# A change to a kernel

A Trainium2 kernel in raw Bass. Each change is traced through the code before it is run; then its result is given, and at the end why.

## The inputs

From the reference program:

~~~python
kernel_name = 'mk_audio_tower_d1_tok_audfeat512_r4_d92cd5'
~~~

The reference program's inputs, by name, type and shape:

~~~text
x: float32 [16, 750, 128]
L0_tok_W1: float32 [128, 512]
L0_tok_b1: float32 [512]
L0_tok_W2: float32 [512, 512]
L0_tok_b2: float32 [512]
L0_tok_W3: float32 [512, 1]
L0_tok_b3: float32 [1]
L0_attn_gamma: float32 [128]
L0_attn_beta: float32 [128]
L0_attn_wq1: float32 [512, 128]
L0_attn_wqd: float32 [512, 3]
L0_attn_wk1: float32 [512, 128]
L0_attn_wkd: float32 [512, 3]
L0_attn_wv1: float32 [512, 128]
L0_attn_wvd: float32 [512, 3]
L0_attn_wout: float32 [128, 512]
L0_ffn_gate_w: float32 [128, 16]
L0_ffn_w1: float32 [16, 128, 512]
L0_ffn_b1: float32 [16, 512]
L0_ffn_w2: float32 [16, 512, 128]
L0_ffn_b2: float32 [16, 128]
L0_ffn_sw1: float32 [128, 512]
L0_ffn_sb1: float32 [512]
L0_ffn_sw2: float32 [512, 128]
L0_ffn_sb2: float32 [128]
~~~

## The kernel

This version passes the check below. Parts that the changes do not touch are left out, as marked.

~~~python
import concourse.bass as bass
from concourse import mybir
from contextlib import ExitStack
F32 = mybir.dt.float32
F32R = mybir.dt.float32r
I32 = mybir.dt.int32
U32 = mybir.dt.uint32
BF16 = mybir.dt.bfloat16
ALU = mybir.AluOpType
ACT = mybir.ActivationFunctionType
AX_X = mybir.AxisListType.X
B, T, C = 16, 750, 128
N = T // 2
PT_ = 125
TT_, NT = T // PT_, N // PT_
D = 512
DC = D // 128
HEADS, DH = 8, 64
E = 16
TOK = B * N
CAP = TOK // E
NE = N + 1
# ... lines 23 to 28 stand in the diff
    if isinstance(value, int) and value <= 0:
        return
    eng.wait_ge(sem, value)
def wait_apart(eng, sem, value, passed):
    wait(eng, sem, value)
    if not isinstance(value, int):
        eng.sem_inc(passed, 1)
def cap(value, most):
    return min(value, most) if isinstance(value, int) else value
def valid(m):
    return not isinstance(m, int) or 0 <= m < B
def build(nc, x, tW1, tb1, tW2, tb2, tW3, tb3, gamma, beta, wq1, wqd, wk1, wkd, wv1, wvd, wout,
          gate_w, ew1, eb1, ew2, eb2, sw1, sb1, sw2, sb2, out):
    ctx = ExitStack()
    with ctx:
        ctx.enter_context(nc.allow_non_contiguous_dma(reason="short vectors, once"))
        def sb(name, shape, dt=F32):
            return ctx.enter_context(nc.sbuf_tensor(name, shape, dt))
        mid = ctx.enter_context(ExitStack())
        def sbm(name, shape, dt=F32):
            return mid.enter_context(nc.sbuf_tensor(name, shape, dt))
        def sem(name):
            return ctx.enter_context(nc.semaphore(name))
        z_dram = nc.dram_tensor("z_scratch", (2 * B, N), F32, kind="Internal").ap()
        table = nc.dram_tensor("token_table", (TOK, ROW), F32, kind="Internal").ap()
        table_b = table.rearrange("(b n) c -> b n c", n=N)
        bank = [ctx.enter_context(nc.psum_tensor(f"bank{i}", [128, 512], F32)) for i in range(8)]
        ident = sb("ident", [128, 128])
        gammac = sb("gammac", [128, 1])
        betac = sb("betac", [128, 1])
        sb1c = sb("sb1c", [128, DC])
        mhalf = sb("mhalf", [PT_, NT])
        probsT = sb("probsT", [128, 2 * N])
# ... lines 62 to 67 stand in the diff
        Hall = sb("Hall", [PT_, B, NT, C])
        sb2b = sb("sb2b", [PT_, C])
        SW2 = sb("SW2", [128, DC, 128])
        SW1 = sb("SW1", [128, D])
        qkd = sbm("qkd", [128, 2, DC, 3])
        vd = sbm("vd", [128, DC, 3])
        WQKT = sbm("WQKT", [128, 2, 2, D], F32R)
        WVT = sbm("WVT", [128, 2, D], F32R)
        WOT = sbm("WOT", [128, DC, 128])
        gate = sbm("gate", [128, E])
        nbias = sbm("nbias", [PT_, HEADS, N])
        grid0 = sbm("grid0", [PT_, N])
        grid1 = sbm("grid1", [PT_, N])
        csT = sbm("csT", [PT_, 2 * TT_, B])
        PASSES = ((0, 0), (0, 1), (1, 0))
        at = [0, DC * D, DC * D + 3 * D, DC * D + 4 * D]
        W2 = tTall[:, at[0]:at[1]].rearrange("p (k n) -> p k n", n=D)
        wraw = tTall[:, at[1]:at[2]].rearrange("p (n m d) -> p n m d", n=3, m=DC)
        woraw = tTall[:, at[2]:at[3]]
        out_rows = out.rearrange("b n c -> (b n) c")
        with ExitStack() as one:
            def sb_(name, shape, dt=F32):
                return one.enter_context(nc.sbuf_tensor(name, shape, dt))
            def sem(name):
                return one.enter_context(nc.semaphore(name))
            W1 = sb_("W1", [128, D])[:]
            W1hl = sb_("W1hl", [128, 2, D], F32R)
            W2hl = sb_("W2hl", [128, 2, DC, D], F32R)
            w3c = sb_("w3c", [128, DC])
            ones_k = sb_("ones_k", [128, 32])
            zacc = sb_("zacc", [128, 4, N])
            b1c = sb_("b1c", [128, DC])
            b2c = sb_("b2c", [128, DC])
            b3c = sb_("b3c", [B, 1])
            dist = sb_("dist", [PT_, N])
            zrow = sb_("zrow", [B, T])
            imp = sb_("imp", [B, T])
            isum = sb_("isum", [B, 2])
            ones_t = sb_("ones_t", [B, T])
            cs = sb_("cs", [B, T + 1])
            X = sb_("X", [PT_, 2, TT_, C])
# ... lines 109 to 113 left out
            diff = sb_("diff", [128, 128], I32)
# ... lines 115 to 122 left out
            s_sm = sem("s_same_expert_steps")
# ... lines 124 to 150 left out
            def _(sp):
# ... lines 152 to 156 left out
                sp.dma_start(b3c[:], tb3.rearrange("(o n) -> o n", o=1).broadcast_to([B, 1])).then_inc(s_w, 16)
                for n, w in enumerate((wq1, wk1, wv1)):
                    sp.dma_start(wraw[:, n], w.rearrange("(m p) d -> p m d", p=128)).then_inc(s_w2, 16)
                for n, w in enumerate((wqd, wkd)):
# ... lines 161 to 169 left out
                sp.dma_start(sb2b[:], sb2.rearrange("(o n) -> o n", o=1).broadcast_to([PT_, C])).then_inc(s_w2, 16)
# ... lines 171 to 190 left out
            def _(pool):
# ... lines 192 to 206 left out
                for h, slope in enumerate(slopes(HEADS)):
                    nc.gpsimd.tensor_scalar(nbias[:, h], dist[:], slope, None, ALU.mult).then_inc(s_pool, 1)
                    pool.wait_ge(s_pool, 9 + 2 * h)
                    nc.gpsimd.affine_select(out=nbias[:, h], in_=nbias[:, h], compare_op=ALU.is_ge, fill=MASKED,
                                            base=N - PT_, pattern=[[-1, N]], channel_multiplier=1).then_inc(s_pool, 1)
                nc.gpsimd.iota(diff[:], pattern=[[-1, 128]], base=128, channel_multiplier=1).then_inc(s_sm, 1)
                pool.wait_ge(s_sm, 3)
                nc.gpsimd.affine_select(out=before[:], in_=same[:], compare_op=ALU.is_gt, fill=0.0, base=0,
                                        pattern=[[1, 128]], channel_multiplier=-1).then_inc(s_bf, 1)
                pool.wait_ge(s_w2, 16 * OTHER_W)
                nc.gpsimd.tensor_scalar(qkd[:, 0], qkd[:, 0], -(DH ** -0.5), None, ALU.mult).then_inc(s_prep, 1)
            @block.tensor
            def _(pe):
                def layer1(g, p):
                    pe.wait_ge(s_xt, 2 * g + 2)
                    for m in range(DC):
                        wait(pe, s_g1, 4 * g + (m == DC - 1))
                        for n, (a, b) in enumerate(PASSES):
# ... lines 225 to 227 left out
                def layer2(g, p, ms):
                    pe.wait_ge(s_hs, 4 * g + 4)
                    for m in ms:
                        wait(pe, s_g2, 4 * g + m - 1)
                        for k in range(DC):
                            for n, (a, b) in enumerate(PASSES):
# ... lines 234 to 319 left out
            def _(dve):
# ... lines 321 to 347 left out
                    dve.wait_ge(s_setup, 4 + n)
                    nc.vector.tensor_tensor(W2hl[:, 1, :, half], W2[:, :, half], W2hl[:, 0, :, half],
                                            ALU.subtract).then_inc(s_ws, 1)
                dve.wait_ge(s_w2l, 16)
                split_w2(0)
                split_h(0, 0)
                dve.wait_ge(s_w, 16 * TOK_W)
                nc.vector.memset(ones_k[:], 1.0).then_inc(s_w3, 1)
                def weigh(g, s, i):
                    p = s % 2
                    for c in range(DC):
                        dve.wait_ge(s_g2, 4 * g + c + 1)
                        if c == 0:
                            wait(dve, s_z, i)
                            nc.vector.tensor_scalar(zacc[:, s], h2[:, p, 0], w3c[:, 0:1], None,
                                                    ALU.mult).then_inc(s_za, 1)
                        else:
                            dve.wait_ge(s_za, 4 * g + c)
                            nc.vector.scalar_tensor_tensor(out=zacc[:, s], in0=h2[:, p, c], scalar=w3c[:, c:c + 1],
                                                           in1=zacc[:, s], op0=ALU.mult, op1=ALU.add).then_inc(s_za, 1)
                def copy_z(i):
                    dve.wait_ge(s_z, i + 1)
                    wait(dve, s_zs, 16 * i)
                    nc.vector.tensor_copy(zsb[:], bank[6][:, :N]).then_inc(s_zc, 1)
                def two_batches(i):
                    for s in range(4):
                        g, p = 4 * i + s, s % 2
                        split_x(g + 1, 1 - p)
                        if isinstance(g, int) and g == 0:
                            split_w2(1)
                        if not isinstance(g, int) or g > 0:
                            weigh(g - 1, (s - 1) % 4, i if s else i - 1)
                        if s == 2 and not (isinstance(i, int) and i == 0):
                            copy_z(i - 1)
                        split_h(g + 1, 1 - p)
                two_batches(0)
                dve.wait_ge(s_sm, 1)
# ... lines 385 to 390 stand in the diff
                copy_z(B // 2 - 1)
                dve.wait_ge(s_sig, 1)
                nc.vector.tensor_scalar(imp[:], imp[:], TEMP, None, ALU.add).then_inc(s_zsum, 1)
                dve.wait_ge(s_zsum, 1)
                nc.vector.reduce_sum(isum[:, 0:1], imp[:], AX_X).then_inc(s_zsum, 1)
                dve.wait_ge(s_zsum, 2)
                nc.vector.reciprocal(isum[:, 1:2], isum[:, 0:1]).then_inc(s_zsum, 1)
                dve.wait_ge(s_zsum, 3)
                nc.vector.tensor_scalar(imp[:], imp[:], isum[:, 1:2], float(N), ALU.mult, ALU.mult).then_inc(s_zsum, 1)
                dve.wait_ge(s_zsum, 4)
                dve.wait_ge(s_pool, 8)
                nc.vector.tensor_tensor_scan(cs[:, 1:T + 1], ones_t[:], imp[:], 0.0, ALU.mult,
                                             ALU.add).then_inc(s_zsum, 1)
                dve.wait_ge(s_cp, 1)
                nc.vector.tensor_copy(csT[:].rearrange("p k b -> p (k b)"), bank[4][:PT_, :2 * TT_ * B])
        with ExitStack() as two:
            def sb_(name, shape, dt=F32):
                return two.enter_context(nc.sbuf_tensor(name, shape, dt))
            def sem(name):
                return two.enter_context(nc.semaphore(name))
            FIRST, LAST = -3, B + 1
            XPAD = N + 2
            XE = XPAD + 1
            SEG = (N, N + PT_, 0)
            LN = 7
            PW = 2 * N + 3
            TW = N + PT_
            X2 = sb_("X2", [PT_, 2, TT_, C])
            csb = sb_("csb", [PT_, 2 * TT_])
            cellmax = sb_("cellmax", [PT_, 2, N])
            overlap = sb_("overlap", [PT_, 2, N])
            Wt = sb_("Wt", [PT_, TT_, N])
            lnstat = sb_("lnstat", [PT_, NT, 6])
            lnmv = sb_("lnmv", [PT_, NT, 2])
            lnve = sb_("lnve", [PT_, NT])
            lnr = sb_("lnr", [PT_, NT])
            gstat = sb_("gstat", [PT_, NT, 6])
# ... lines 428 to 506 left out
            block = two.enter_context(nc.Block())
# ... lines 508 to 513 left out
            def _(sp):
                def body(b, u):
# ... lines 516 to 520 left out
                    if valid(m):
# ... lines 522 to 525 left out
                        sp.dma_start(probsT[m // 2 * E:(m // 2 + 1) * E, m % 2 * N:(m % 2 + 1) * N], pTs[:]
# ... lines 527 to 543 left out
            def _(pe):
# ... lines 545 to 556 left out
                def transpose_probs(b, c, q):
# ... lines 558 to 560 left out
                    for half, blocks in enumerate((((0, 0), (1, 0), (2, 0)), ((1, 1), (2, 1), (2, 2)))):
                        wait(pe, (s_pt0, s_pt1)[half], 2 * n + q)
                        for k, (i, j) in enumerate(blocks):
# ... lines 564 to 588 left out
                def project_qk(m, c, u):
                    pe.wait_ge(s_xt, m + 1)
                    for n, g in enumerate((G0, G1)):
# ... lines 592 to 599 left out
                        for n_, (a, x_) in enumerate(PASSES):
# ... lines 601 to 603 left out
                def project_v(m, c, u):
                    pe.wait_ge(s_qk, 8 * m + 2 * c + 1)
                    for n_, (a, x_) in enumerate(PASSES):
# ... lines 607 to 697 left out
                for n, (src, _) in enumerate(split_weights + [(woraw.rearrange("p (m d) -> p m d", m=DC), WOT)]):
# ... lines 699 to 703 left out
            def _(act):
                def exps(b, c, part):
                    n, r = 4 * b + c, c % 2
                    for k, (i, q) in enumerate(ORDER[part]):
                        w = (i + 1) * PT_
                        act.wait_ge(s_s, 6 * n + 2 * part + k + 1)
                        nc.scalar.activation(P[:, 2 * r + q, SEG[i]:SEG[i] + w], P[:, 2 * r + q, SEG[i]:SEG[i] + w],
                                             ACT.Exp, bias=nmax[:, 2 * r + q, i:i + 1], scale=-1.0,
                                             accum_out=psum_[:, r, i, q:q + 1]).then_inc(s_ex, 1)
                def copy_probs(b, c, q):
                    n, r = 4 * b + c, c % 2
                    wait(act, s_o, n - 1)
                    for half, w in enumerate((TW if q else N, TW)):
# ... lines 717 to 725 left out
                def body(b, u):
                    for h in range(HEADS):
# ... lines 728 to 777 left out
                        if isinstance(b, int) and (b, h) == (-2, 0):
                            for n, (_, dst) in enumerate(split_weights):
# ... lines 780 to 786 left out
            def _(pool):
# ... lines 788 to 792 left out
                def rsqrt(ve, r, mv, grow_, eps, s, n):
                    nc.gpsimd.tensor_scalar(ve[:], mv[:, :, 1], grow_, eps, ALU.mult, ALU.add).then_inc(s, 1)
                    pool.wait_ge(s, n + 1)
                    nc.gpsimd.tensor_tensor(r[:], ve[:], mhalf[:], ALU.pow).then_inc(s, 1)
                def ln_apply(dst, m, mv, r, s, n):
                    nc.gpsimd.tensor_tensor(dst[:, :, 0:C], Hall[:, m], mv[:, :, 0:1].broadcast_to([PT_, NT, C]),
                                            ALU.subtract).then_inc(s, 1)
                    pool.wait_ge(s, n + 3)
                    nc.gpsimd.tensor_tensor(dst[:, :, 0:C], dst[:, :, 0:C],
                                            r[:, :, None].broadcast_to([PT_, NT, C]), ALU.mult).then_inc(s, 1)
# ... lines 803 to 826 left out
            def _(dve):
# ... lines 828 to 833 left out
                def biased_max(b, c, part):
# ... lines 835 to 838 left out
                    for i, q in ORDER[part]:
                        w, at = (i + 1) * PT_, 0 if i else 2 * PT_
                        nc.vector.tensor_tensor_reduce(
                            out=P[:, 2 * r + q, SEG[i]:SEG[i] + w], in0=bS[q][:PT_, at:at + w],
                            in1=nbias[:, 2 * c + q, (2 - i) * PT_:N], scale=1.0, scalar=MASKED, op0=ALU.add,
                            op1=ALU.min, accum_out=nmax[:, 2 * r + q, i:i + 1]).then_inc(s_s, 1)
                def body(b, u):
                    for h in range(HEADS):
                        c, part = h // 2, h % 2
                        if isinstance(b, int) and (b, h) == (-2, 0):
                            for n, (_, dst) in enumerate(split_weights):
# ... lines 850 to 853 left out
                        if part == 1 and valid(m):
# ... lines 855 to 857 left out
                            nc.vector.tensor_tensor(OT[:, d].rearrange("p (t i) -> p t i", i=PT_),
                                                    bO[:, :N].rearrange("p (t i) -> p t i", i=PT_),
                                                    PT[:, d % 2, 1:4, N:TW], ALU.mult).then_inc(s_o, 1)
# ... lines 861 to 863 left out
                        if part == 1 and valid(m):
                            n = 4 * m + d
                            dve.wait_ge(s_vt0, n + 1)
                            nc.vector.scalar_tensor_tensor(out=tap1[:, 2], in0=G0[:, 1:N + 1], scalar=vd[:, d, 1:2],
                                                           in1=tap0[:, 2], op0=ALU.mult, op1=ALU.add
# ... lines 869 to 871 left out
                            nc.vector.scalar_tensor_tensor(out=VT[:], in0=G0[:, 2:N + 2], scalar=vd[:, d, 2:3],
                                                           in1=tap1[:, 2], op0=ALU.mult, op1=ALU.add
                                                           ).then_inc(s_vt, 1)
                        m, d = pair_before(b, c, 1)
                        if part == 0 and valid(m):
# ... lines 877 to 880 left out
                            nc.vector.tensor_copy(precw[:, d % 2], prec[:, d % 2, :, :, None].broadcast_to(
# ... lines 882 to 884 left out
                        if p in (0, 2, 4, 6) and valid(m):
                            for q in range(2):
# ... lines 887 to 889 left out
                                nc.vector.scalar_tensor_tensor(out=tap1[:, q], in0=ps[:, 1:N + 1],
                                                               scalar=qkd[:, q, d, 1:2], in1=tap0[:, q],
                                                               op0=ALU.mult, op1=ALU.add).then_inc(s_t1, 1)
                                dve.wait_ge(s_t1, n + 1)
                                wait(dve, s_sp, 8 * (m - 1) + 2 * d + 2)
                                nc.vector.scalar_tensor_tensor(out=QK[:, q, d], in0=ps[:, 2:N + 2],
                                                               scalar=qkd[:, q, d, 2:3], in1=tap1[:, q],
                                                               op0=ALU.mult, op1=ALU.add).then_inc(s_qk, 1)
                        if h == 0 and valid(b - 2):
                            m = b - 2
                            dve.wait_ge(s_le, m + 1)
                            nc.vector.reduce_sum(lsum[:], lg[:], AX_X).then_inc(s_lf, 1)
# ... lines 902 to 904 left out
                            nc.vector.tensor_tensor(row[:, :, C:ROW], lg[:],
                                                    lrec[:, :, None].broadcast_to([PT_, NT, E]),
                                                    ALU.mult).then_inc(s_lf, 1)
# ... lines 908 to 925 left out
                            nc.vector.tensor_tensor(xnThl[:, u, 1, 2:XPAD], xnT[:], xnThl[:, u, 0, 2:XPAD],
                                                    ALU.subtract).then_inc(s_xt, 1)
                        if h == 1 and valid(b - 2):
                            m = b - 2
                            dve.wait_ge(s_pp, m + 1)
                            wait(dve, s_ps, 16 * m)
                            nc.vector.tensor_copy(pTs[:], G1[:E, :N]).then_inc(s_pc, 1)
                        if h == 1 and valid(b + 3):
                            m = b + 3
                            wait(dve, s_wt, 6 * m)
                            nc.vector.tensor_copy(csb[:], csT[:, :, m]).then_inc(s_csb, 1)
                        if h == 3 and valid(b - 1):
                            m, base = b - 1, LN * (b - 1)
                            dve.wait_ge(s_wo, m + 1)
                            wait(dve, s_gp, 4 * m)
                            nc.vector.tensor_tensor(Hall[:, m], Hall[:, m],
                                                    G2[:PT_, :NT * C].rearrange("p (t c) -> p t c", c=C),
                                                    ALU.add).then_inc(s_g, 1)
                            wait_apart(dve, s_g, base + 1, s_on[0])
                            ln_stats(lambda t: Hall[:, m, t], gstat, gmv, s_g, base + 1)
                        if h == 7 and valid(b - 1):
                            m = b - 1
                            dve.wait_ge(s_lp, m + 1)
                            nc.vector.reduce_max(lmax[:], G1[:PT_, :NT * E].rearrange("p (t e) -> p t e", e=E),
                                                 AX_X).then_inc(s_lm, 1)
                            dve.wait_ge(s_lm, 2 * m + 1)
                            nc.vector.tensor_tensor(lg[:], G1[:PT_, :NT * E].rearrange("p (t e) -> p t e", e=E),
                                                    lmax[:, :, None].broadcast_to([PT_, NT, E]),
                                                    ALU.subtract).then_inc(s_lm, 1)
                bodies(dve, body)
        mid.close()
        EW1 = sb("EW1", [128, 2, D])
        EW2 = sb("EW2", [128, 2, DC, C])
        EB1 = sb("EB1", [128, 2, DC])
        EB2 = sb("EB2", [PT_, 2, C])
        with ExitStack() as three:
            def sb_(name, shape, dt=F32):
# ... lines 963 to 970 stand in the diff
            NSUB = 5
            SLOT = PT_ // NSUB
            NA = CAP // SLOT
            AW = 16
            COLS = TILES * PAIRS * E
            GE = 8
            NG = E // GE
            ROUND = 1.5 * 2.0 ** 23
            HALF = COLS // 2
            HOT_HALF = 3 + NA + SLOT
            HOT = 2 * HOT_HALF
            HOT_LISTS = HOT + NG + 1
# ... lines 983 to 994 stand in the diff
            ties = sb_("ties", [128, 2 * N])
            room = sb_("room", [128, 2])
            chosen = sb_("chosen", [128, 2 * N])
            place = sb_("place", [128, 2 * N])
            ones_r = sb_("ones_r", [128, 2 * N])
            quot = sb_("quot", [PT_, COLS])
            fa = sb_("fa", [PT_, COLS], BF16)
            fb = sb_("fb", [PT_, COLS], BF16)
            pidx = sb_("pidx", [PT_, 1])
            hotA = sb_("hotA", [PT_, COLS // GE, AW, GE], BF16)
            hotB = sb_("hotB", [PT_, SLOT, COLS], BF16)
            diagi = sb_("diagi", [128, GE], I32)
            diag = sb_("diag", [128, GE])
            picked = sb_("picked", [128, NG, SLOT, GE])
            lists = sb_("lists", [128, NG, SLOT])
            listT = sb_("listT", [SLOT, NG, AW, GE])
            spread = sb_("spread", [SLOT, 2 * PT_ - SLOT])
            slots = sb_("slots", [128, N])
            ends = sb_("ends", [128, TILES])
            passed = sb_("passed", [128, N])
            tile_of = sb_("tile_of", [128, E])
            ids = [[sb_(f"ids{r}_{k}", [PT_, 1], U32) for k in range(NT)] for r in range(RING)]
            tok = sb_("tok", [PT_, RING, NT, ROW])
            tokT = sb_("tokT", [128, 2, N])
            hE = sb_("hE", [128, 2, DC, N])
            score = sb_("score", [PT_, 2, NT])
            yE = sb_("yE", [PT_, 2, NT, C])
            CHOSEN_B, LIST_B, SMALL_B, IDX_B = (bank[0], bank[1]), (bank[3], bank[4]), bank[5], bank[1]
            SH_B, SY_B = (bank[6], bank[7]), bank[2]
            H_BANKS, TOK_B, Y_B = (0, 1, 3, 4), bank[5], (bank[2], bank[6])
            s_c = sem("s_pool_consts2")
            s_i = sem("s_dve_consts2")
            s_h = sem("s_shared_h_in_psum")
            s_hr = sem("s_shared_h_ready")
            s_y = sem("s_shared_y_in_psum")
            s_yc = sem("s_shared_y_copied")
            s_yr = sem("s_shared_sum_ready")
            s_out = [sem(f"s_shared_stored{u}") for u in range(RS)]
            s_hb = sem("s_shared_bias_added")
            s_n = sem("s_count_ready")
            s_tot = sem("s_total_in_psum")
            s_thr = sem("s_threshold_steps")
# ... lines 1037 to 1054 left out
            block = three.enter_context(nc.Block())
# ... lines 1056 to 1062 left out
            def load_expert(eng, e, u):
# ... lines 1064 to 1066 left out
                eng.dma_start(EB2[:, u], eb2[e].rearrange("(o n) -> o n", o=1).broadcast_to([PT_, C])
# ... lines 1068 to 1081 left out
            def _(pool):
# ... lines 1083 to 1094 left out
                def add_bias(b):
                    nc.gpsimd.tensor_tensor(Hall[:, b], Hall[:, b], sb2b[:, None, :].broadcast_to([PT_, NT, C]),
                                            ALU.add).then_inc(s_hb, 1)
                def add_shared(b):
                    pool.wait_ge(s_yc, b + 1)
                    pool.wait_ge(s_hb, b + 1)
                    nc.gpsimd.tensor_tensor(oS[:, b % RS], oS[:, b % RS], Hall[:, b], ALU.add).then_inc(s_yr, 1)
# ... lines 1102 to 1107 left out
                def scatter(e, r):
                    pool.wait_ge(s_ys, NT * (e + 1))
                    wait_apart(pool, s_sc, 16 * NT * e, s_on[1])
                    for k in range(NT):
                        nc.gpsimd.indirect_dma_start(
                            out=out_rows, out_offset=bass.IndirectOffsetOnAxis(ap=ids[r][k][:, 0:1], axis=0),
                            in_=yE[:, r % 2, k], in_offset=None, compute_op=ALU.add,
# ... lines 1115 to 1122 left out
                    add_shared(b)
                for b in range(B - RS, B):
                    pool.wait_ge(s_out[b % RS], 16 * (b // RS + 1))
                def turn(i):
                    for r in range(RING):
                        e = RING * i + r
                        scatter(e, r)
                        if exists(e + AHEAD):
                            gather(e + AHEAD, (r + AHEAD) % RING)
                turns(pool, turn)
                pool.wait_ge(s_sc, 16 * NT * E)
                for r in range(RING):
                    pool.wait_ge(s_ga[r], 16 * NT * (E // RING))
            @block.tensor
            def _(pe):
                def shared(n):
                    turn, q = n // 4, n % 4
                    if q < 2 and turn < B:
                        b = turn
                        for m in (2 * q, 2 * q + 1):
                            wait(pe, s_hr, 4 * b + m - 1)
                            nc.tensor.matmul(SH_B[m % 2][:, :N], SW1[:, m * 128:(m + 1) * 128],
                                             tTall[:, b * N:(b + 1) * N], start=True, stop=True).then_inc(s_h, 1)
                    if q >= 2 and turn > 0:
                        b = turn - 1
                        if q == 2:
                            pe.wait_ge(s_hr, 4 * b + 4)
                            wait(pe, s_yc, b)
                        for i in range(6 * (q - 2), 6 * (q - 1)):
                            t, k = i // DC, i % DC
                            last = nc.tensor.matmul(SY_B[:PT_, t * C:(t + 1) * C],
                                                    hS[:, b % 2, k, t * PT_:(t + 1) * PT_], SW2[:, k],
                                                    start=(k == 0), stop=(k == DC - 1))
                        if q == 3:
                            last.then_inc(s_y, 1)
                def shared_units(first, end):
                    for n in range(first, end):
# ... lines 1160 to 1167 stand in the diff
                pe.wait_ge(s_sel, 2)
                nc.tensor.matmul(SMALL_B[:, 2:3], same[:], cnt[:, 1:2], start=True, stop=True)
                nc.tensor.matmul(SMALL_B[:, 3:4], before[:], cnt[:, 2:3], start=True, stop=True).then_inc(s_m, 1)
                shared_units(done + 1, done + 4)
                pe.wait_ge(s_sel, 8)
                nc.tensor.matmul(SMALL_B[:, 4:5], before[:], place[:, 2 * N - 1:2 * N], start=True,
                                 stop=True).then_inc(s_m, 1)
                pe.wait_ge(s_sel, 9)
                for j in range(TILES):
                    last = nc.tensor.transpose(CHOSEN_B[j // 3][:PT_, (j % 3) * 128:(j % 3 + 1) * 128],
                                               chosen[:, j * PT_:(j + 1) * PT_], ident[:])
                last.then_inc(s_m, 1)
                shared_units(done + 4, done + 10)
                hotA2 = hotA[:].rearrange("p c a e -> p (c a e)")
                def collect(j, first, final):
                    for pair in range(PAIRS):
                        for g in range(NG):
                            c0 = j * PAIRS * E + pair * E + g * GE
                            last = nc.tensor.matmul(LIST_B[g][:, 0:SLOT * GE], hotA2[:, c0 * AW:(c0 + GE) * AW],
                                                    hotB[:, :, c0:c0 + GE], start=first and pair == 0,
                                                    stop=final and pair == PAIRS - 1)
                    return last
                pe.wait_ge(s_hot, HOT_HALF)
                pe.wait_ge(s_c, 3)
                for j in range(TILES // 2):
                    collect(j, j == 0, False)
                shared_units(done + 10, done + 13)
                pe.wait_ge(s_hot, HOT)
                for j in range(TILES // 2, TILES):
                    last = collect(j, False, j == TILES - 1)
                last.then_inc(s_m, 1)
                pe.wait_ge(s_hot, HOT_LISTS)
                for g in range(NG):
                    last = nc.tensor.transpose(SMALL_B[:SLOT, 8 + g * 128:8 + (g + 1) * 128], lists[:, g], ident[:])
# ... lines 1202 to 1208 stand in the diff
                    nc.tensor.matmul(IDX_B[:PT_, :NT * E], spread[:, at:at + PT_],
                                     listT[:, :, a:NA:NSUB].rearrange("b g k e -> b k g e"),
                                     start=(a == 0), stop=False)
                for k in range(NT):
                    last = nc.tensor.matmul(IDX_B[:PT_, k * E:(k + 1) * E], passed[:, k * PT_:(k + 1) * PT_],
                                            tile_of[:], start=False, stop=(k == NT - 1))
                last.then_inc(s_m, 1)
                shared_units(done + 13, UNITS)
                def transpose_tokens(e, r, turn):
                    pe.wait_ge(s_ga[r], 16 * NT * (turn + 1))
                    wait(pe, s_tc, e)
                    for k in range(NT):
                        last = nc.tensor.transpose(TOK_B[:, k * PT_:(k + 1) * PT_], tok[:, r, k, 0:C],
                                                   ident[:PT_, :PT_])
                    last.then_inc(s_tp, 1)
                def turn(i):
                    for r in range(RING):
                        e, u = RING * i + r, r % 2
                        pe.wait_ge(s_ew[u], 16 * 4 * (2 * i + r // 2 + 1))
                        pe.wait_ge(s_tc, e + 1)
                        for m in range(DC):
                            nc.tensor.matmul(bank[H_BANKS[m]][:, :N], EW1[:, u, m * 128:(m + 1) * 128], tokT[:, u],
                                             start=True, stop=True).then_inc(s_eh, 1)
                        if exists(e + 1):
                            transpose_tokens(e + 1, (r + 1) % RING, i + (r == RING - 1))
                        pe.wait_ge(s_ehr, 4 * e + 4)
                        wait(pe, s_yb, e - 1)
                        for t in range(NT):
                            for k in range(DC):
                                last = nc.tensor.matmul(Y_B[u][:PT_, t * C:(t + 1) * C],
                                                        hE[:, u, k, t * PT_:(t + 1) * PT_], EW2[:, u, k],
                                                        start=(k == 0), stop=(k == DC - 1))
                        last.then_inc(s_ey, 1)
                transpose_tokens(0, 0, 0)
                pe.wait_ge(s_idx, 1)
                pe.wait_ge(s_yc, B)
                turns(pe, turn)
            @block.scalar
            def _(act):
                def gelu_shared(b):
                    u = b % 2
                    for m in range(DC):
                        act.wait_ge(s_h, 4 * b + m + 1)
                        if m == 0:
                            wait(act, s_y, b - 1)
                        nc.scalar.activation(hS[:, u, m], SH_B[m % 2][:, :N], ACT.Gelu_apprx_tanh,
                                             bias=sb1c[:, m:m + 1]).then_inc(s_hr, 1)
                def copy_shared(b):
                    act.wait_ge(s_y, b + 1)
                    wait(act, s_out[b % RS], 16 * (b // RS))
                    nc.scalar.copy(oS[:, b % RS], SY_B[:PT_, :NT * C].rearrange("p (t c) -> p t c", c=C)
                                   ).then_inc(s_yc, 1)
                for b in range(B + 1):
                    if b < B:
                        gelu_shared(b)
                    if b > 0:
                        copy_shared(b - 1)
                def turn(i):
                    for r in range(RING):
                        e, u = RING * i + r, r % 2
                        for m in range(DC):
                            act.wait_ge(s_eh, 4 * e + m + 1)
                            nc.scalar.activation(hE[:, u, m], bank[H_BANKS[m]][:, :N], ACT.Gelu_apprx_tanh,
                                                 bias=EB1[:, u, m:m + 1]).then_inc(s_ehr, 1)
# ... lines 1273 to 1304 stand in the diff
                                        accum_out=cnt[:, 2:3]).then_inc(s_sel, 1)
                dve.wait_ge(s_sel, 2)
                dve.wait_ge(s_c, 1)
                nc.vector.tensor_tensor_scan(ties[:], ones_r[:], tied[:], 0.0, ALU.mult, ALU.add).then_inc(s_sel, 1)
                dve.wait_ge(s_m, 1)
                nc.vector.tensor_scalar(room[:, 0:1], SMALL_B[:, 2:3], -1.0, float(CAP), ALU.mult,
                                        ALU.add).then_inc(s_sel, 1)
                dve.wait_ge(s_sel, 4)
                nc.vector.tensor_tensor(room[:, 1:2], room[:, 0:1], SMALL_B[:, 3:4], ALU.subtract).then_inc(s_sel, 1)
                dve.wait_ge(s_sel, 5)
                nc.vector.scalar_tensor_tensor(out=ties[:], in0=ties[:], scalar=room[:, 1:2], in1=tied[:],
                                               op0=ALU.is_le, op1=ALU.mult).then_inc(s_sel, 1)
                dve.wait_ge(s_sel, 6)
                nc.vector.tensor_tensor(chosen[:], over[:], ties[:], ALU.add).then_inc(s_sel, 1)
                dve.wait_ge(s_sel, 7)
                nc.vector.tensor_tensor_scan(place[:], ones_r[:], chosen[:], 0.0, ALU.mult, ALU.add).then_inc(s_sel, 1)
                dve.wait_ge(s_sel, 8)
                dve.wait_ge(s_m, 2)
                nc.vector.scalar_tensor_tensor(out=chosen[:], in0=place[:], scalar=SMALL_B[:, 4:5], in1=chosen[:],
                                               op0=ALU.add, op1=ALU.mult).then_inc(s_sel, 1)
                nc.vector.tensor_scalar(ends[:], place[:, PT_ - 1::PT_], SMALL_B[:, 4:5], None,
                                        ALU.add).then_inc(s_end, 1)
                dve.wait_ge(s_m, 3)
                dve.wait_ge(s_c, 2)
                for n in range(2):
                    half = slice(n * HALF, (n + 1) * HALF)
                    nc.vector.tensor_scalar(quot[:, half], CHOSEN_B[n][:PT_, :HALF], 1.0 / SLOT,
                                            -(1.0 + SLOT // 2) / SLOT, ALU.mult, ALU.add).then_inc(s_hot, 1)
                    dve.wait_ge(s_hot, HOT_HALF * n + 1)
                    nc.vector.tensor_scalar(fa[:, half], quot[:, half], ROUND, -ROUND, ALU.add,
                                            ALU.add).then_inc(s_hot, 1)
                    dve.wait_ge(s_hot, HOT_HALF * n + 2)
                    nc.vector.scalar_tensor_tensor(out=fb[:, half], in0=fa[:, half], scalar=-float(SLOT),
                                                   in1=CHOSEN_B[n][:PT_, :HALF], op0=ALU.mult,
                                                   op1=ALU.add).then_inc(s_hot, 1)
                    for a in range(NA):
                        nc.vector.tensor_scalar(hotA[:, n * HALF // GE:(n + 1) * HALF // GE, a], fa[:, half].rearrange("p (c e) -> p c e", e=GE),
                                                float(a), pidx[:, 0:1], ALU.is_equal, ALU.mult).then_inc(s_hot, 1)
                    dve.wait_ge(s_hot, HOT_HALF * n + 3)
                    for b in range(SLOT):
                        nc.vector.tensor_scalar(hotB[:, b, half], fb[:, half], float(b + 1), None,
                                                ALU.is_equal).then_inc(s_hot, 1)
# ... lines 1347 to 1353 stand in the diff
                    if j == 0:
                        nc.vector.tensor_scalar(passed[:], slots[:], ends[:, 0:1], None, ALU.is_ge).then_inc(s_end, 1)
# ... lines 1356 to 1362 stand in the diff
                        "p (b e) -> p b e", e=GE), diag[:, None, :].broadcast_to([128, SLOT, GE]),
                        ALU.mult).then_inc(s_hot, 1)
                dve.wait_ge(s_hot, HOT_LISTS - 1)
                nc.vector.reduce_sum(lists[:].rearrange("p g b -> p (g b)"),
                                     picked[:].rearrange("p g b e -> p (g b) e"), AX_X).then_inc(s_hot, 1)
                dve.wait_ge(s_m, 5)
                nc.vector.tensor_copy(listT[:].rearrange("b g a e -> b (g a e)"), SMALL_B[:SLOT, 8:8 + E * AW]
                                      ).then_inc(s_hot, 1)
                dve.wait_ge(s_m, 6)
                nc.vector.tensor_copy(idx[:].rearrange("p e k -> p k e"), IDX_B[:PT_, :NT * E].rearrange(
                    "p (k e) -> p k e", e=E)).then_inc(s_idx, 1)
                def take_ids(e, r):
                    for k in range(NT):
                        last = nc.vector.tensor_copy(ids[r][k][:], idx[:, e, k:k + 1])
                    last.then_inc(s_id, 1)
                def take_tokens(e, r):
                    dve.wait_ge(s_tp, e + 1)
                    nc.vector.tensor_copy(tokT[:, r % 2], TOK_B[:, :N]).then_inc(s_tc, 1)
                    wait(dve, s_ys, NT * (e - 1))
                    nc.vector.tensor_copy(score[:, r % 2], tok[:, r, :, bass.ds(C + e, 1)].rearrange(
                        "p k o -> p (k o)")).then_inc(s_scr, 1)
                def turn(i):
                    for r in range(RING):
                        e, u = RING * i + r, r % 2
                        if exists(e + 1):
                            take_tokens(e + 1, (r + 1) % RING)
                        dve.wait_ge(s_ey, e + 1)
                        dve.wait_ge(s_scr, e + 1)
                        wait(dve, s_sc, 16 * NT * (e - 1))
                        nc.vector.tensor_tensor(yE[:, u], Y_B[u][:PT_, :NT * C].rearrange(
                            "p (t c) -> p t c", c=C), EB2[:, u, None, :].broadcast_to([PT_, NT, C]),
                            ALU.add).then_inc(s_yb, 1)
                        dve.wait_ge(s_yb, e + 1)
                        for k in range(NT):
                            nc.vector.tensor_scalar(yE[:, u, k], yE[:, u, k], score[:, u, k:k + 1], None,
                                                    ALU.mult).then_inc(s_ys, 1)
                        if exists(e + AHEAD):
                            wait(dve, s_sc, 16 * NT * e)
# ... lines 1401 to 1411 left out
def kernel(**inputs):
# ... lines 1413 to 1422 left out
    for i, (shape, dtype) in enumerate(_OUTS):
# ... lines 1424 to 1429 left out
~~~

## The check

Each version is built for the chip and then run in the instruction-level simulator with its race detector on. The run must end, and the outputs must be finite and agree with the reference within bounds. A version can fail by a data race, a semaphore race, a deadlock, NaN or inf, wrong values, a read of memory that it has not written, or a refusal by the build. The simulator fills memory that was never written with NaN and refuses most reads of bytes that still belong to an earlier tile.

## Change 1, to the kernel above

~~~diff
--- before.py
+++ after.py
@@ -23,6 +23,7 @@
 ROW = C + E
 TEMP, EPS = 1e-5, 1e-5
 MASKED = 3.4028234663852886e38
+BITS = 30
 def slopes(heads):
     return [2.0 ** (-8.0 * (h + 1) / heads) for h in range(heads)]
 def wait(eng, sem, value):
@@ -62,6 +63,7 @@
         idx = sb("idx", [PT_, E, NT], U32)
         thr = sb("thr", [128, 1], I32)
         cnt = sb("cnt", [128, 4])
+        tries = sb("tries", [128, BITS // 2, 3], I32)
         same = sb("same", [128, 128])
         before = sb("before", [128, 128])
         tTall = sb("tTall", [128, TOK])
@@ -385,6 +387,9 @@
                 nc.vector.tensor_scalar(diff[:], diff[:], E - 1, None, ALU.bitwise_and).then_inc(s_sm, 1)
                 dve.wait_ge(s_sm, 2)
                 nc.vector.tensor_scalar(same[:], diff[:], 0.0, None, ALU.is_equal).then_inc(s_sm, 1)
+                for n in range(BITS // 2):
+                    for k in range(3):
+                        nc.vector.memset(tries[:, n, k:k + 1], (k + 1) << (BITS - 2 - 2 * n)).then_inc(s_sm, 1)
                 with dve.Fori(1, B // 2) as i:
                     two_batches(i)
                 weigh(2 * B - 1, 3, B // 2 - 1)
@@ -963,8 +968,7 @@
                 return three.enter_context(nc.sbuf_tensor(name, shape, dt))
             def sem(name):
                 return three.enter_context(nc.semaphore(name))
-            TOPBIT = 29
-            STEPS = TOPBIT + 1
+            STEPS = BITS // 2
             RS = 3
             TILES = T // PT_
             PAIRS = B // 2
@@ -983,12 +987,12 @@
             AHEAD = 3
             RING = 4
             UNITS = 4 * (B + 1)
-            STEP_UNITS = [(k + 1) * 46 // STEPS for k in range(STEPS)]
+            STEP_UNITS = [(k + 1) * 45 // STEPS for k in range(STEPS)]
             SHARED_BEFORE = 13
             hS = sb_("hS", [128, 2, DC, N])
             oS = sb_("oS", [PT_, RS, NT, C])
-            step = sb_("step", [128, 2], I32)
-            cand = sb_("cand", [128, 1], I32)
+            reached = sb_("reached", [128, 3])
+            cand = sb_("cand", [128, 3], I32)
             grow = sb_("grow", [128, 1], I32)
             over = sb_("over", [128, 2 * N])
             tied = sb_("tied", [128, 2 * N])
@@ -1160,8 +1164,8 @@
                         shared(n)
                 done = 0
                 for k in range(STEPS):
-                    pe.wait_ge(s_n, k + 1)
-                    nc.tensor.matmul(SMALL_B[:, 0:1], same[:], cnt[:, 0:1], start=True, stop=True).then_inc(s_tot, 1)
+                    pe.wait_ge(s_n, 3 * k + 3)
+                    nc.tensor.matmul(SMALL_B[:, 8:11], same[:], cnt[:, 0:3], start=True, stop=True).then_inc(s_tot, 1)
                     shared_units(done, STEP_UNITS[k])
                     done = STEP_UNITS[k]
                 shared_units(done, done + 1)
@@ -1202,7 +1206,7 @@
                 last.then_inc(s_m, 1)
                 pe.wait_ge(s_hot, HOT_LISTS + 1)
                 pe.wait_ge(s_c, 7)
-                pe.wait_ge(s_i, 3)
+                pe.wait_ge(s_i, 4)
                 pe.wait_ge(s_end, TILES + 1)
                 for a in range(NSUB):
                     at = PT_ - SLOT - a * SLOT
@@ -1273,32 +1277,32 @@
                 turns(act, turn)
             @block.vector
             def _(dve):
-                def count(n):
-                    nc.vector.tensor_scalar(over[:], probsT[:], cand[:, 0:1].bitcast(F32), 0.0, ALU.is_ge, ALU.add,
-                                            accum_out=cnt[:, 0:1]).then_inc(s_n, 1)
-                def decide(n, k):
+                def count():
+                    for k in range(3):
+                        nc.vector.tensor_scalar(over[:], probsT[:], cand[:, k:k + 1].bitcast(F32), 0.0, ALU.is_ge,
+                                                ALU.add, accum_out=cnt[:, k:k + 1]).then_inc(s_n, 1)
+                def decide(n):
                     dve.wait_ge(s_tot, n + 1)
-                    nc.vector.scalar_tensor_tensor(out=grow[:], in0=SMALL_B[:, 0:1], scalar=float(CAP),
-                                                   in1=step[:, k:k + 1], op0=ALU.is_ge, op1=ALU.mult).then_inc(s_thr, 1)
+                    nc.vector.tensor_scalar(reached[:], SMALL_B[:, 8:11], float(CAP), float(1 << (BITS - 2 - 2 * n)),
+                                            ALU.is_ge, ALU.mult).then_inc(s_thr, 1)
                     dve.wait_ge(s_thr, 4 * n + 1)
-                    nc.vector.scalar_tensor_tensor(out=cand[:], in0=grow[:], scalar=thr[:, 0:1],
-                                                   in1=step[:, 1 - k:2 - k], op0=ALU.bitwise_or,
-                                                   op1=ALU.bitwise_or).then_inc(s_thr, 1)
+                    with nc.allow_low_precision(reason="a sum of three equal powers of two or zeros, exact"):
+                        nc.vector.reduce_sum(grow[:], reached[:], AX_X).then_inc(s_thr, 1)
+                    dve.wait_ge(s_thr, 4 * n + 2)
                     if n < STEPS - 1:
-                        dve.wait_ge(s_thr, 4 * n + 2)
-                        count(n + 1)
+                        nc.vector.scalar_tensor_tensor(out=cand[:], in0=tries[:, n + 1], scalar=thr[:, 0:1],
+                                                       in1=grow[:, 0:1].broadcast_to([128, 3]), op0=ALU.bitwise_or,
+                                                       op1=ALU.bitwise_or).then_inc(s_thr, 1)
+                        dve.wait_ge(s_thr, 4 * n + 3)
+                        count()
                     nc.vector.tensor_tensor(thr[:], thr[:], grow[:], ALU.bitwise_or).then_inc(s_thr, 1)
-                    nc.vector.tensor_scalar(step[:, k:k + 1], step[:, 1 - k:2 - k], 1, None,
-                                            ALU.logical_shift_right).then_inc(s_thr, 1)
-                    dve.wait_ge(s_thr, 4 * n + 4)
+                    dve.wait_ge(s_thr, 4 * n + (4 if n < STEPS - 1 else 3))
                 nc.vector.memset(thr[:], 0).then_inc(s_i, 1)
-                nc.vector.memset(cand[:], 1 << TOPBIT).then_inc(s_i, 1)
-                nc.vector.memset(step[:, 0:1], 1 << TOPBIT).then_inc(s_i, 1)
-                nc.vector.memset(step[:, 1:2], 1 << (TOPBIT - 1)).then_inc(s_i, 1)
-                dve.wait_ge(s_i, 4)
-                count(0)
+                nc.vector.tensor_copy(cand[:], tries[:, 0]).then_inc(s_i, 1)
+                dve.wait_ge(s_i, 2)
+                count()
                 for n in range(STEPS):
-                    decide(n, n % 2)
+                    decide(n)
                 nc.vector.tensor_scalar(over[:], probsT[:], thr[:, 0:1].bitcast(F32), 0.0, ALU.is_gt, ALU.add,
                                         accum_out=cnt[:, 1:2]).then_inc(s_sel, 1)
                 nc.vector.tensor_scalar(tied[:], probsT[:], thr[:, 0:1].bitcast(F32), 0.0, ALU.is_equal, ALU.add,
@@ -1347,7 +1351,7 @@
                 dve.wait_ge(s_c, 5)
                 nc.vector.tensor_scalar(diagi[:], diagi[:], GE - 1, None, ALU.bitwise_and).then_inc(s_i, 1)
                 nc.vector.tensor_scalar(tile_of[:], same[:, 0:E], float(PT_), None, ALU.mult).then_inc(s_i, 1)
-                dve.wait_ge(s_i, 5)
+                dve.wait_ge(s_i, 3)
                 nc.vector.tensor_scalar(diag[:], diagi[:], 0.0, None, ALU.is_equal).then_inc(s_i, 1)
                 for j in range(TILES):
                     dve.wait_ge(s_end, j + 1)
@@ -1356,7 +1360,7 @@
                     else:
                         nc.vector.scalar_tensor_tensor(out=passed[:], in0=slots[:], scalar=ends[:, j:j + 1],
                                                        in1=passed[:], op0=ALU.is_ge, op1=ALU.add).then_inc(s_end, 1)
-                dve.wait_ge(s_i, 7)
+                dve.wait_ge(s_i, 5)
                 dve.wait_ge(s_m, 4)
                 for g in range(NG):
                     nc.vector.tensor_tensor(picked[:, g], LIST_B[g][:, :SLOT * GE].rearrange(
~~~

### Trace

1. The hunks in order.
 - `BITS = 30` is added. `tries` [128,15,3] I32 joins the kernel-wide tensors.
 - In the first block, 45 `memset`s fill `tries`, each incrementing `s_sm`.
 - `STEPS` goes from 30 to 15, and `TOPBIT` is gone.
 - `STEP_UNITS` uses 45, `step` is removed, `reached` [128,3] F32 is added, and `cand` grows to three columns.
 - PE waits `s_n` at 3k+3 and writes `SMALL_B[:, 8:11]` from `cnt[:, 0:3]`.
 - PE's `s_i` wait goes from 3 to 4.
 - `count`, `decide` and the setup are rewritten around `over`, `cnt`, `grow`, `thr`, `s_thr`, `s_i`.
 - DVE's `s_i` waits go from 5 to 3 and from 7 to 5.

2. `tries` fill. For n=0 the values are 1<<28, 2<<28, 3<<28. For n=7 the shift is 14, and for n=14 it is 0, giving 1, 2, 3. The largest, 0x30000000, is below 2^31, and each is a two-bit number, exact in fp32. All 15×3 columns are written. Every row is read later as `tries[:, 0]` or `tries[:, n + 1]` up to row 14, in the third block, after the first has ended. No read of an unwritten column arises.

3. Can the extra `s_sm` increments satisfy a wait early? The printed order is pool's iota (1), `bitwise_and` after wait 1 (2), `is_equal` after wait 2 (3), then the memsets (4 to 48). Pool waits at 3 for `same`. A memset would have to finish before `is_equal` to spoil this; the Trainium skill calls VectorE's queue strict FIFO and says the next op does not start until the pipe empties, so the third increment is `is_equal`'s. The old `s_i` pair `diagi` and `tile_of`, with a wait on the first count alone, has the same shape. The count is sound.

4. `s_n` and PE. `count()` gives three increments. Before step 0 the value is 3, matching 3·0+3; at k=7 it is 24; at k=14 it is 45, from one initial call and 14 calls under `n < STEPS - 1`. Each matmul increments `s_tot` once, and `decide(n)` waits n+1. The last wait is 15 against 15 increments, so no hang starts here.

5. `s_thr` by hand.
 - n=0: `reached` 1, `reduce_sum` 2, `cand` 3, `thr` 4. The waits are 1, 2, 3, 4.
 - n=7: the base is 28, with waits 29, 30, 31, 32.
 - n=14: the base is 56; `reached` 57, sum 58, `thr` 59. The final wait is 4·14+3=59.
 No wait exceeds its supply. The RAW pairs are covered: `reached` to sum, `grow` to `cand`, `cand` to `count`, and `thr` to the next `cand`. The final `thr` is waited for before `over` and `tied` are computed.

6. `s_i`. `thr` memset 1, `cand` copy 2, wait 2. Then `diagi` is 3, `tile_of` 4, `diag` 5. The wait at 3 means `diagi` has finished, the one at 5 means `diag` has, and PE's 4 means `tile_of` has. Each renumbered wait names its producer.

7. Do the three back-to-back `count` instructions race on `over`? All three write `over[:]` with no wait between them, and nobody reads these interim contents. They are on one VectorE queue; the skill's FIFO plus the start-to-start drain keeps their writes in sequence. Its warning concerns a later read of a fresh result, and no instruction in the trio reads `over` or the previous accumulator. The accumulators go to different `cnt` columns. The next write of `over` by `is_gt` follows `s_tot` 15, which follows `s_n` 45. How the detector treats same-engine write after write is not shown, so a small doubt remains, although nothing printed makes it a failure.

8. Cross-engine reuse of `cnt` and `cand`. PE reads `cnt[:, 0:3]` in matmul n; DVE rewrites it only after `s_tot` n+1. Columns 1 and 2 now hold candidate counts and are overwritten by the `is_gt` and `is_equal` accumulators, again after `s_tot` 15. `cand` is rewritten after the counts that read it, through the same chain. PE then waits `s_sel` 2 before reading columns 1 and 2.

9. PSUM bank 5. Matmul n+1 writes `SMALL_B[:, 8:11]` after `s_n`, whose counts follow the `s_thr` wait on `reached`, so DVE's read is over. Columns 2, 3 and 4 are written after the search. The transposes into column 8 onward come after `HOT_LISTS`, later still. With `start=True` each search matmul stands alone, so cleared bits harm nothing. `reached` has one PSUM input, which is legal.

10. Is the arithmetic right? Totals are non-increasing in the candidate, so the number of candidates with total ≥ `CAP` is the two-bit digit. `reached` holds 2^shift or 0, and the sum is 0 to 3 times 2^shift. At shift 28 that is at most 805306368, exact in fp32 and in I32 range. `thr | grow` sets disjoint bits. The old search tried bits 29 to 0 under the same test; 15 digits cover the same 30. The values agree.

11. Operand legality. The `bitwise_or` pair uses I32 for `tries`, `thr` and `grow`; the skill has raw-bit mode exact on 32-bit lanes with unconverted 4-byte pointer scalars. `grow` is broadcast to [128,3] with a zero step, in shape with `tries[:, n + 1]`. The fp32-to-I32 `reduce_sum` stands inside `nc.allow_low_precision`. All operands start at partition 0. `tensor_copy` of `tries[:, 0]` is exact for these values.

12. Schedule of shared units. `STEP_UNITS[k]` is 3(k+1): 3, 24 at k=7, 45 at the end, then up to 58 before the index copy and 68 = `UNITS` after. If pool does `SHARED_BEFORE` = 13 adds first, it needs `s_yc` 13, whose unit is 4·13+3=55, below 58. The old bound was 59. Pool's own lines are left out, but the printed margin holds.

13. Space. `tries` adds 180 bytes, `reached` and `cand` 20, and `step` frees 8 per partition. The growth is small, and the total cannot be formed.

14. Weighing. No certain fault appears in steps 2 to 13. The riskiest access is the unordered trio of writes to `over`, closed by the single in-order queue and by `s_tot` before any reuse. The forecast is a run that ends with the reference's values.

Verdict before the run: it passes the check (chance of passing: 84 in 100).

### Result

The version failed with a data race.

~~~text
RaceCondition: Single-core race (core 0)
WRITE(over) without proper synchronization with prior op WRITE(over) which is DVE instruction #2194, but this WRITE is only synchronized with DVE instructions through #2193.
Prior Instruction I-14274 : DVE TensorScalarPtr wait:S[s_dve_consts2]>=2 out=[dt.float32@over_set:[[750, 128], [1, 750]], dt.float32@cnt_set:[[4, 128], [1, 1]]] in=[dt.float32@probsT_set:[[750, 128], [1, 750]], dt.float32@cand_set:[[3, 128], [1, 1]], 0] op0=AluOpType.is_ge reverse0=False op1=AluOpType.add reverse1=False apply_transpose=False is_tensor_scalar_addr=False is_scalar_tensor_tensor=False is_tensor_tensor_scan=False negate_second_output=False  update:S[s_count_ready]++1
Current Instruction I-14275 : DVE TensorScalarPtr out=[dt.float32@over_set:[[750, 128], [1, 750]], dt.float32@cnt_set+1:[[4, 128], [1, 1]]] in=[dt.float32@probsT_set:[[750, 128], [1, 750]], dt.float32@cand_set+1:[[3, 128], [1, 1]], 0] op0=AluOpType.is_ge reverse0=False op1=AluOpType.add reverse1=False apply_transpose=False is_tensor_scalar_addr=False is_scalar_tensor_tensor=False is_tensor_tensor_scan=False negate_second_output=False  update:S[s_count_ready]++1
~~~

## Trying a fix

The message names two DVE writes of `over`. I-14274, which waits `s_dve_consts2` >= 2 and accumulates in `cnt` column 0, is DVE instruction #2194. I-14275, accumulating in column 1, is synchronized only through #2193. They are k=0 and k=1 of the first `count()`. The change's `for k in range(3)` repeats the write of `over[:]` with no wait; the old `count` wrote it once per step. Step 7 saw this trio but took queue order for synchronization. The k=1, k=2 pair and every later `count()` have the same slip. A repair can supply waits or separate outputs. `over`, `tied` and `ties` have one shape and are idle during the search, so separate outputs leave the counts of `s_n` alone.

~~~diff
--- before.py
+++ after.py
@@ -1279,6 +1279,6 @@
             def _(dve):
                 def count():
-                    for k in range(3):
-                        nc.vector.tensor_scalar(over[:], probsT[:], cand[:, k:k + 1].bitcast(F32), 0.0, ALU.is_ge,
+                    for k, unused in enumerate((over, tied, ties)):
+                        nc.vector.tensor_scalar(unused[:], probsT[:], cand[:, k:k + 1].bitcast(F32), 0.0, ALU.is_ge,
                                                 ALU.add, accum_out=cnt[:, k:k + 1]).then_inc(s_n, 1)
                 def decide(n):
~~~

Each instruction of a trio now writes its own tensor and its own `cnt` column. The next trio, and the final writes of `over`, `tied` and `ties`, come after an `s_tot` wait that follows all three `s_n` increments. No semaphore count or space total changes. What remains is a second fault hidden by the first, in the integer `reduce_sum`, the broadcast of `grow` or a left-out user of `ties`; none is evident, so a pass is likely. Chance of passing: 87 in 100.

The patched version passed the check.

The passing run confirms that the shared output was the only fault this check finds; the patched version was not run on a chip. The patch cures the overlap without adding a wait and gives up no part of the change. That `tied` and `ties` are idle during the search rests in part on left-out lines of other engines; the pass bears it out. A wait on `s_n` between the instructions of a trio is another repair that the message allows; it was not run.

## Why change 1 failed

The deciding rule comes from the message: the detector orders two VectorE writes of the same bytes only through a wait or an explicit drain, not by queue position. Before the change, `dve.wait_ge(s_tot, n + 1)`, which follows PE's wait on `s_n`, stood between one write of `over` and the next.

On a chip the results would likely stand (not run). The trio's comparison flags are never read: only the accumulators are, and the final `is_gt` rewrites `over` after `s_tot` 15. So the code makes this a checker objection, even though the VectorE page says an unheld next op starts earlier and gives no ordering of overlapping writes.

The trace in hindsight. Step 7 reached the exact place and closed it wrongly: "the skill's FIFO plus the start-to-start drain keeps their writes in sequence". It took issue order for completion order. The same skill page qualifies the drain: it is "**not** a data-visibility fence", and "A next op that is not held starts earlier". All three instructions have the same partition starts, so by that page's model nothing holds the second or third.

Step 7 also treated dead contents as excusing the overlap, and then kept only a small doubt because nothing printed made it a failure. Step 14 named the trio as the riskiest access and closed it with the same false reason, "the single in-order queue"; its `s_tot` wait comes only after all three. Printed code gave the warning: `decide` waits on `s_thr` or `s_tot` before reusing a result, and the old code issued only one `count` instruction between two waits on `s_tot`.

Step 3 leaned on the same drain sentence for the order of `s_sm` increments. That reason is too strong, yet those lines remain in the patched version, so the checker accepts them. The recounted `s_n`, `s_thr`, `s_i` and unit numbers hold.

To carry over. When a change turns one instruction into a loop on the same engine, check every output, including a throwaway one beside an accumulator, for a write by the preceding trip with no wait between. A queue's issue order did not satisfy this detector, even for contents nobody reads.
